# A change to a kernel

A Trainium2 kernel in raw Bass. Each change is traced through the code before it is run; then its result is given, and at the end why.

## The inputs

From the reference program:

~~~python
kernel_name = 'mk_xattn_seq_d2_seqx_r2_2a613f'
~~~

The reference program's inputs, by name, type and shape:

~~~text
x: float32 [2, 2048, 512]
ctx_1024: float32 [2, 77, 512]
mask_BxSxS2_ik0: int32 [2, 2048, 77]
L0_xattn_Wq: float32 [512, 512]
L0_xattn_bq: float32 [512]
L0_xattn_Wk: float32 [512, 512]
L0_xattn_bk: float32 [512]
L0_xattn_Wv: float32 [512, 512]
L0_xattn_bv: float32 [512]
L1_xattn_W_qkv: float32 [1536, 512]
L1_xattn_b_qkv: float32 [1536]
L1_xattn_W_o: float32 [512, 512]
L1_xattn_b_o: float32 [512]
L1_xattn_ln_gamma: float32 [512]
L1_xattn_ln_beta: float32 [512]
~~~

## The kernel

This version passes the check below. Parts that the changes do not touch are left out, as marked.

~~~python
from contextlib import ExitStack
import concourse.bass as bass
from concourse import mybir
F32 = mybir.dt.float32
F32R = mybir.dt.float32r
I32 = mybir.dt.int32
ALU = mybir.AluOpType
ACT = mybir.ActivationFunctionType
AX_X = mybir.AxisListType.X
BATCH, SEQ, DIM, KEYS = 2, 2048, 512, 77
HEADS = 16
HEAD_DIM = DIM // HEADS
P = 128
CH = DIM // P
GROUP_HEADS = P // HEAD_DIM
TILES = 4
BLOCK = TILES * P
BLOCKS = BATCH * SEQ // BLOCK
UNITS = BLOCKS * CH
GCOLS = GROUP_HEADS * KEYS
KC = 3
KROWS = -(-GCOLS // KC)
KSTART = [min(c * KROWS, GCOLS - KROWS) for c in range(KC)]
NEG = -1000000000.0
LN_EPS = 1e-05
SCALE = 1.0 / float(HEAD_DIM) ** 0.5
TURN = 2 * CH
FIRST = TURN
TURNS = 2
LOOP_END = FIRST + TURN * TURNS
SP_TURNS = 2
OUT_SHARE = [5, 5, 5, 8, 7, 8, 7, 3, 3, 3, 3, 3]
STEPS = UNITS + 2
LAST = BLOCKS - 1
def xattn_kernel(nc, xT, x, mask, ctxT, w0k, w0q, w0v, w1q, w1k, w1v, w1o, cols, rows, out):
    with ExitStack() as ctx:
        def sb(name, shape, dt=F32, stack=ctx):
            return stack.enter_context(nc.sbuf_tensor(name, shape, dt))
        def sem(name):
            return ctx.enter_context(nc.semaphore(name))
        with ExitStack() as prep:
            raw1 = sb("raw1", [P, CH, DIM], F32, prep)
            v1_h = sb("v1_h", [KEYS, BATCH, DIM], F32R, prep)
            v1_l = sb("v1_l", [KEYS, BATCH, DIM], F32R, prep)
            ctxT_sb = sb("ctxT_sb", [P, CH, BATCH * KEYS], F32, prep)
            v1T = sb("v1T", [P, CH, BATCH * KEYS], F32, prep)
            v0T = sb("v0T", [P, CH, BATCH * KEYS], F32, prep)
            raw3 = sb("raw3", [P, CH, DIM], F32, prep)
            v0o = sb("v0o", [KEYS, BATCH, DIM], F32, prep)
            raw0 = sb("raw0", [P, CH, DIM], F32, prep)
            k0T = sb("k0T", [P, CH, BATCH * KEYS], F32, prep)
            k1T = sb("k1T", [P, CH, BATCH * KEYS], F32, prep)
            bq0_wide = sb("bq0_wide", [P, CH, P], F32, prep)
            bo_sb = sb("bo_sb", [P, DIM], F32, prep)
            sb("unused", [P, 408], F32, prep)
            raw2 = sb("raw2", [P, CH, DIM], F32, prep)
        ct_h = sb("ct_h", [P, 2, CH, BLOCK], F32R)
        ct_l = sb("ct_l", [P, 2, CH, BLOCK], F32R)
        pt_h = sb("pt_h", [KROWS, KC, BLOCK], F32R)
        pt_l = sb("pt_l", [KROWS, KC, BLOCK], F32R)
        prob = sb("prob", [P, 2, TILES, GCOLS])
# ... lines 62 to 71 left out
        v0_l = sb("v0_l", [KEYS, BATCH, DIM], F32R)
        kd_h = sb("kd_h", [P, BATCH, CH, GCOLS], F32R)
        kd_l = sb("kd_l", [P, BATCH, CH, GCOLS], F32R)
        vd_h = sb("vd_h", [KROWS, BATCH, CH, KC, P], F32R)
        vd_l = sb("vd_l", [KROWS, BATCH, CH, KC, P], F32R)
        cols_sb = sb("cols_sb", [P, 6, CH])
        rows_sb = sb("rows_sb", [P, 2, DIM])
        bk1_scaled = sb("bk1_scaled", [P, CH])
        ident = sb("ident", [P, P])
        minus_half = sb("minus_half", [P, TILES])
        x_raw = sb("x_raw", [P, CH, BLOCK])
        x_h = sb("x_h", [P, CH, BLOCK], F32R)
        x_l = sb("x_l", [P, CH, BLOCK], F32R)
        mask_sb = sb("mask_sb", [P, TILES, KEYS], I32)
        n0 = sb("n0", [P, TILES, KEYS])
        m0 = sb("m0", [P, TILES, KEYS])
        e0 = sb("e0", [P, TILES, KEYS])
        stat0 = sb("stat0", [P, 3, TILES])
        p0_h = sb("p0_h", [KEYS, 2, BLOCK], F32R)
        p0_l = sb("p0_l", [KEYS, 2, BLOCK], F32R)
        q_h = sb("q_h", [P, 2, BLOCK], F32R)
        q_l = sb("q_l", [P, 2, BLOCK], F32R)
        mx = sb("mx", [P, 2, TILES, GROUP_HEADS])
        sm = sb("sm", [P, 2, TILES, GROUP_HEADS])
        rc = sb("rc", [P, 2, TILES, GROUP_HEADS])
        bn6 = sb("bn6", [P, TILES, 6])
        both = sb("both", [P, TILES, 3])
        diff = sb("diff", [P, TILES])
# ... lines 100 to 102 left out
        rs = sb("rs", [P, TILES])
        nb = sb("nb", [P, TILES])
        bank = [ctx.enter_context(nc.psum_tensor(f"bank{n}", [P, 512], F32)) for n in range(8)]
        last_out = [bank[7], bank[1], bank[2], bank[6]]
        ps_q, ps_s, ps_t, ps_pv, ps_out, ps_0 = bank[0], bank[1:3], bank[3:5], bank[5], bank[6], bank[7]
        ld_ctx, ld_cols, ld_rows = sem("ld_ctx"), sem("ld_cols"), sem("ld_rows")
        ld_w0k, ld_w0q, ld_w0v, ld_w1q = [sem("ld_w0k0"), sem("ld_w0k1")], [sem("ld_w0q0"), sem("ld_w0q1")], sem("ld_w0v"), sem("ld_w1q")
        ld_w1k, ld_w1v, ld_w1o = sem("ld_w1k"), sem("ld_w1v"), sem("ld_w1o")
        ld_xT, ld_mask, ld_bo = sem("ld_xT"), sem("ld_mask"), sem("ld_bo")
        ld_x = [sem(f"ld_x{t}") for t in range(TILES)]
        vd_placed = sem("vd_placed")
        stored = [sem(f"stored{t}") for t in range(TILES)]
        mm_k0T, mm_a0, mm_c0, mm_v0T = sem("mm_k0T"), sem("mm_a0"), sem("mm_c0"), sem("mm_v0T")
        mm_v0, mm_u, mm_k1T, mm_v1T, mm_v1 = sem("mm_v0"), sem("mm_u"), sem("mm_k1T"), sem("mm_v1T"), sem("mm_v1")
        k0T_ready, v0T_ready, k1T_ready, v1T_ready = sem("k0T_ready"), sem("v0T_ready"), sem("k1T_ready"), sem("v1T_ready")
        wq_h_ready, wo_h_ready, u_h_ready, v1_h_ready = sem("wq_h_ready"), sem("wo_h_ready"), sem("u_h_ready"), sem("v1_h_ready")
        bk1_ready = sem("bk1_ready")
        a0_ready, c0_ready, bq0_ready, u_ready, v0o_ready = sem("a0_ready"), sem("c0_ready"), sem("bq0_ready"), sem("u_ready"), sem("v0o_ready")
        v0_h_ready, v0_ready, kd_h_ready, kd_ready = sem("v0_h_ready"), sem("v0_ready"), sem("kd_h_ready"), sem("kd_ready")
        v1_ready, wq_ready, wo_ready = sem("v1_ready"), sem("wq_ready"), sem("wo_ready")
        ident_zero, ident_ready, kd_zero, vd_zero, const_ready = sem("ident_zero"), sem("ident_ready"), sem("kd_zero"), sem("vd_zero"), sem("const_ready")
        q_done, s_done, t_done, pv_done, out_done = sem("q_done"), sem("s_done"), sem("t_done"), sem("pv_done"), sem("out_done")
        l0_done, p0t_done = sem("l0_done"), sem("p0t_done")
        qh_ready, exp_done, pth_ready, cth_ready = sem("qh_ready"), sem("exp_done"), sem("pth_ready"), sem("cth_ready")
        xh_ready, exp0_done, p0h_ready, z_done = sem("xh_ready"), sem("exp0_done"), sem("p0h_ready"), sem("z_done")
        ql_ready, max_done, sum_done, rcp_done = sem("ql_ready"), sem("max_done"), sem("sum_done"), sem("rcp_done")
        ptl_ready, ctl_ready, y_done, bn_done, nb_done = sem("ptl_ready"), sem("ctl_ready"), sem("y_done"), sem("bn_done"), sem("nb_done")
        last_gamma_done, last_beta_done = sem("last_gamma_done"), sem("last_beta_done")
        both_done, diff_done, within_done, between_done, var_done = sem("both_done"), sem("diff_done"), sem("within_done"), sem("between_done"), sem("var_done")
        neg0_done, kept0_done = sem("neg0_done"), sem("kept0_done")
        add0_done, sel0_done, max0_done, sub0_done = sem("add0_done"), sem("sel0_done"), sem("max0_done"), sem("sub0_done")
        sum0_done, rcp0_done, prob0_done, p0l_ready = sem("sum0_done"), sem("rcp0_done"), sem("prob0_done"), sem("p0l_ready")
        prob_done, xl_ready = sem("prob_done"), sem("xl_ready")
        rs_done, gamma_done, beta_done = sem("rs_done"), sem("gamma_done"), sem("beta_done")
        def units(i, k):
            return TURN * i + k
        def tiles(i, k, t):
            return TILES * TURN * i + TILES * k + t
        def chunks(i, k, c):
            return KC * TURN * i + KC * k + c
        def blocks(i, b):
            return 2 * i + b
        def wait(eng, semaphore, count):
            if not (type(count) is int and count <= 0):
                eng.wait_ge(semaphore, count)
        def unit_exists(i, k):
            return type(i) is not int or 0 <= k < UNITS
        def block_exists(i, b):
            return type(i) is not int or 0 <= b < BLOCKS
        def run(eng, step):
            for k in range(FIRST):
                step(0, k)
            with eng.Fori(0, TURNS) as i:
                for k in range(FIRST, FIRST + TURN):
                    step(i, k)
            for k in range(LOOP_END, STEPS):
                step(0, k)
        def part3(a_h, a_l, b_h, b_l):
            return ((a_h, b_h), (a_l, b_h), (a_h, b_l))
        def f32(ap):
            return ap.bitcast(F32)
        def wide(ap, n):
            return ap.unsqueeze(2).to_broadcast([ap.shape[0], ap.shape[1], n])
        block = ctx.enter_context(nc.Block())
        @block.sync
        def _(sp):
            sp.dma_start(ctxT_sb[:], ctxT.rearrange("(c p) k -> p c k", p=P)).then_inc(ld_ctx, 16)
            for raw, w, loaded in ((raw0, w0k, ld_w0k), (raw1, w0q, ld_w0q)):
                for h in range(2):
                    own = slice(h * DIM // 2, (h + 1) * DIM // 2)
                    sp.dma_start(raw[:, :, own], w.rearrange("(c p) e -> p c e", p=P)[:, :, own]).then_inc(loaded[h], 16)
            sp.dma_start(x_raw[:].rearrange("p c t -> p (c t)"), xT[0, 0]).then_inc(ld_xT, 16)
            sp.dma_start(raw3[:], w0v.rearrange("(c p) e -> p c e", p=P)).then_inc(ld_w0v, 16)
            sp.dma_start(raw2[:], w1q.rearrange("(c p) e -> p c e", p=P)).then_inc(ld_w1q, 16)
            sp.wait_ge(mm_k0T, 2)
            sp.dma_start(raw0[:], w1k.rearrange("(c p) e -> p c e", p=P)).then_inc(ld_w1k, 16)
            sp.wait_ge(mm_a0, 2)
            sp.dma_start(raw1[:], w1v.rearrange("(c p) e -> p c e", p=P)).then_inc(ld_w1v, 16)
            sp.wait_ge(mm_v0T, 2)
            sp.dma_start(raw3[:], w1o.rearrange("(c p) e -> p c e", p=P)).then_inc(ld_w1o, 16)
            def next_inputs(i, b):
                if not block_exists(i, b + 1):
                    return
                j = i + (b + 1) // 2
                wait(sp, xl_ready, CH * blocks(i, b + 1))
                wait(sp, sel0_done, blocks(i, b + 1))
                sp.dma_start(x_raw[:].rearrange("p c t -> p (c t)"), xT[(b + 1) % 2, j]).then_inc(ld_xT, 16)
                sp.dma_start(mask_sb[:].rearrange("p t k -> p (t k)"), mask[(b + 1) % 2, j]).then_inc(ld_mask, 16)
            def load_rows(i, b, t):
                if not block_exists(i, b):
                    return
                wait(sp, stored[t], 16 * blocks(i, b))
                sp.dma_start(y[:, t, :], x[b % 2, TILES * (i + b // 2) + t]).then_inc(ld_x[t], 16)
            def store(i, b):
                if not block_exists(i, b):
                    return
                for t in range(TILES):
                    wait(sp, beta_done, TILES * blocks(i, b) + t + 1)
                    sp.dma_start(out[b % 2, i + b // 2, t], y[:, t, :]).then_inc(stored[t], 16)
                    if t > 0:
                        load_rows(i, b + 1, t - 1)
                load_rows(i, b + 1, TILES - 1)
            next_inputs(0, 0)
            sp.wait_ge(vd_zero, 2)
            for part, blocks_of, ready in ((v1_h, vd_h, v1_h_ready), (v1_l, vd_l, v1_ready)):
                sp.wait_ge(ready, BATCH)
                for c in range(KC):
                    done = KSTART[c] if c == 0 else KSTART[c - 1] + KROWS
                    while done < KSTART[c] + KROWS:
# ... lines 212 to 219 left out
                        done += m
            sp.wait_ge(mm_u, BATCH)
            sp.wait_ge(wq_ready, CH)
            for t in range(TILES):
                load_rows(0, 0, t)
            next_inputs(0, 1)
            with sp.Fori(0, SP_TURNS) as i:
                for b in (2, 3):
                    next_inputs(i, b)
                    store(i, b - 2)
            for b in range(2 + 2 * SP_TURNS, BLOCKS + 1):
                next_inputs(0, b)
                store(0, b - 2)
            for t, (semaphore, count) in enumerate(((beta_done, TILES * LAST + 1), (last_beta_done, 1),
                                                    (beta_done, TILES * LAST + 2), (last_beta_done, 2))):
                sp.wait_ge(semaphore, count)
                sp.dma_start(out[LAST % 2, LAST // 2, t], y[:, t, :]).then_inc(stored[t], 16)
            for t in range(TILES):
                sp.wait_ge(stored[t], 16 * BLOCKS)
        @block.gpsimd
        def _(pool):
            def x_rest(i, b, c):
                if not block_exists(i, b):
                    return
                wait(pool, xh_ready, CH * blocks(i, b) + c + 1)
                nc.gpsimd.tensor_tensor(x_l[:, c], x_raw[:, c], f32(x_h[:, c]), ALU.subtract).then_inc(xl_ready, 1)
            nc.gpsimd.memset(ident[:], 0.0).then_inc(ident_zero, 1)
            pool.wait_ge(ident_zero, 1)
            nc.gpsimd.affine_select(out=ident[:], in_=ident[:], compare_op=ALU.not_equal, fill=1.0, base=0,
                                    pattern=[[-1, P]], channel_multiplier=1).then_inc(ident_ready, 1)
            nc.gpsimd.memset(minus_half[:], -0.5).then_inc(const_ready, 1)
            for part in (kd_h, kd_l):
                nc.gpsimd.memset(f32(part[:]), 0.0).then_inc(kd_zero, 1)
            for c in range(CH):
                x_rest(0, 0, c)
            for part in (vd_h, vd_l):
                nc.gpsimd.memset(f32(part[:]), 0.0).then_inc(vd_zero, 1)
            def wo_rest(c):
                pool.wait_ge(wo_h_ready, c + 1)
                nc.gpsimd.tensor_tensor(wo_l[:, c], raw3[:, c], f32(wo_h[:, c]), ALU.subtract).then_inc(wo_ready, 1)
            def scale_probs(i, k, t):
                if not unit_exists(i, k):
                    return
                wait(pool, rcp_done, tiles(i, k, t) + 1)
                ap = prob[:, k % 2, t].rearrange("p (h k) -> p h k", k=KEYS)
                nc.gpsimd.tensor_tensor(ap, ap, wide(rc[:, k % 2, t], KEYS), ALU.mult).then_inc(prob_done, 1)
            def root(i, b, h):
                if not block_exists(i, b):
                    return
                own = slice(2 * h, 2 * h + 2)
                wait(pool, var_done, 2 * blocks(i, b) + h + 1)
                nc.gpsimd.tensor_tensor(rs[:, own], ve[:, own], minus_half[:, own], ALU.pow).then_inc(rs_done, 1)
            def affine(i, b, t):
                if not block_exists(i, b):
                    return
                m = TILES * blocks(i, b) + t
                wait(pool, z_done, m + 1)
                nc.gpsimd.tensor_tensor(y[:, t], y[:, t], rows_sb[:, 0], ALU.mult).then_inc(gamma_done, 1)
                wait(pool, gamma_done, m + 1)
                nc.gpsimd.tensor_tensor(y[:, t], y[:, t], rows_sb[:, 1], ALU.add).then_inc(beta_done, 1)
            def step(i, k):
                g, b = k % CH, k // CH
                scale_probs(i, k - 1, 3)
                if type(i) is int and k == 1:
                    wo_rest(0)
                if g == 3:
                    x_rest(i, b + 1, 2)
                    x_rest(i, b + 1, 3)
                if g == 0:
                    affine(i, b - 2, 0)
                scale_probs(i, k, 0)
                if type(i) is int and k == 1:
                    wo_rest(1)
                if g == 1:
                    affine(i, b - 2, 2)
                scale_probs(i, k, 1)
                if type(i) is int and k == 1:
                    wo_rest(2)
                if g == 3:
                    root(i, b - 1, 0)
                if g == 0:
                    root(i, b - 2, 1)
                    affine(i, b - 2, 1)
                scale_probs(i, k, 2)
                if type(i) is int and k == 1:
                    wo_rest(3)
                if g == 2:
                    x_rest(i, b + 1, 0)
                    x_rest(i, b + 1, 1)
                if g == 1:
                    affine(i, b - 2, 3)
            pool.wait_ge(ld_rows, 16)
            pool.wait_ge(const_ready, 1)
            run(pool, step)
            root(0, LAST, 0)
            root(0, LAST, 1)
            for n, t in enumerate((0, 2)):
                m = TILES * LAST
                pool.wait_ge(z_done, m + t + 1)
                nc.gpsimd.tensor_tensor(y[:, t], y[:, t], rows_sb[:, 0], ALU.mult).then_inc(gamma_done, 1)
                pool.wait_ge(gamma_done, m + n + 1)
                nc.gpsimd.tensor_tensor(y[:, t], y[:, t], rows_sb[:, 1], ALU.add).then_inc(beta_done, 1)
        @block.scalar
        def _(act):
            act.dma_start(cols_sb[:].rearrange("p a c -> p (a c)"), cols).then_inc(ld_cols, 16)
            act.dma_start(mask_sb[:].rearrange("p t k -> p (t k)"), mask[0, 0]).then_inc(ld_mask, 16)
            flat = rows.rearrange("(o n) -> o n", o=1)
            act.dma_start(bo_sb[:], flat[:, 2 * DIM:3 * DIM].to_broadcast([P, DIM])).then_inc(ld_bo, 16)
            act.dma_start(rows_sb[:].rearrange("p a d -> p (a d)"),
                          flat[:, 0:2 * DIM].to_broadcast([P, 2 * DIM])).then_inc(ld_rows, 16)
            def leave(banks, made, to, bias, ready, scale=1.0):
                for c in range(CH):
                    act.wait_ge(made, c // 2 + 1)
                    src = banks[c // 2][:, 0:2 * BATCH * KEYS].rearrange("p (e k) -> p e k", e=2)[:, c % 2]
                    nc.scalar.activation(to[:, c], src, ACT.Identity, bias=bias[:, c:c + 1], scale=scale).then_inc(ready, 1)
            def round_x(i, b, first, last):
                if not block_exists(i, b):
                    return
                wait(act, ld_xT, 16 * (blocks(i, b) + 1))
                wait(act, q_done, CH * blocks(i, b))
                for c in range(first, last):
                    nc.scalar.activation(x_h[:, c], x_raw[:, c], ACT.Copy).then_inc(xh_ready, 1)
            def exp0(i, b):
                if not block_exists(i, b):
                    return
                wait(act, sub0_done, blocks(i, b) + 1)
                wait(act, p0t_done, blocks(i, b))
                nc.scalar.activation(e0[:], m0[:], ACT.Exp).then_inc(exp0_done, 1)
            def round_p0(i, b):
                if not block_exists(i, b):
                    return
                wait(act, p0t_done, blocks(i, b) + 1)
                nc.scalar.activation(p0_h[:, b % 2], ps_0[0:KEYS, :], ACT.Copy).then_inc(p0h_ready, 1)
            def round_q(i, k):
                if not unit_exists(i, k):
                    return
                wait(act, q_done, units(i, k) + 1)
                nc.scalar.activation(q_h[:, k % 2], ps_q[:], ACT.Identity,
                                     bias=cols_sb[:, 3, k % CH:k % CH + 1]).then_inc(qh_ready, 1)
            act.wait_ge(ld_cols, 16)
            leave(bank[1:3], mm_k0T, k0T, cols_sb[:, 1], k0T_ready)
# ... lines 361 to 368 left out
            def round_u(b):
                act.wait_ge(mm_u, b + 1)
                nc.scalar.activation(u_h[:, b], bank[5 + b][0:KEYS, :], ACT.Copy).then_inc(u_h_ready, 1)
# ... lines 372 to 374 left out
            def exps(i, k, t):
                if not unit_exists(i, k):
                    return
                wait(act, max_done, tiles(i, k, t) + 1)
                for h in range(GROUP_HEADS):
                    own = slice(h * KEYS, (h + 1) * KEYS)
                    e = nc.scalar.activation(prob[:, k % 2, t, own], ps_s[t % 2][:, own], ACT.Exp, bias=mx[:, k % 2, t, h:h + 1])
                e.then_inc(exp_done, 1)
            def round_pt(i, k, c):
                if not unit_exists(i, k):
                    return
                wait(act, t_done, chunks(i, k, c) + 1)
                nc.scalar.activation(pt_h[:, c], ps_t[c % 2][0:KROWS, :], ACT.Copy).then_inc(pth_ready, 1)
            def round_ct(i, k):
                if not unit_exists(i, k):
                    return
                wait(act, pv_done, units(i, k) + 1)
                nc.scalar.activation(ct_h[:, k // CH % 2, k % CH], ps_pv[:], ACT.Copy).then_inc(cth_ready, 1)
            def normalise(i, b, t):
                if not block_exists(i, b):
                    return
                wait(act, nb_done, 2 * blocks(i, b) + t // 2 + 1)
                nc.scalar.activation(y[:, t], y[:, t], ACT.Identity, bias=nb[:, t:t + 1],
                                     scale=rs[:, t:t + 1]).then_inc(z_done, 1)
            def step(i, k):
                g, b = k % CH, k // CH
                round_pt(i, k - 2, 2)
                exps(i, k, 0)
                if type(i) is int and k == 0:
                    round_u(1)
                if g == 0:
                    normalise(i, b - 2, 1)
                if g == 3:
                    round_p0(i, b + 1)
                if g == 1:
                    normalise(i, b - 2, 2)
                exps(i, k, 1)
                round_ct(i, k - 2)
                if g == 1:
                    normalise(i, b - 2, 3)
                    exp0(i, b + 1)
                round_pt(i, k - 1, 0)
                if type(i) is int and k == 0:
                    leave(bank[5:7], mm_v1T, v1T, cols_sb[:, 5], v1T_ready)
                exps(i, k, 2)
                round_q(i, k + 1)
                if type(i) is int and k == 0:
                    for v in range(BATCH):
                        act.wait_ge(mm_v1, v + 1)
                        nc.scalar.activation(v1_h[:, v], bank[5 + v][0:KEYS, :], ACT.Copy).then_inc(v1_h_ready, 1)
                round_pt(i, k - 1, 1)
                if g == 2:
                    round_x(i, b + 1, 0, 2)
                exps(i, k, 3)
                if type(i) is int and k == 0:
                    act.wait_ge(ld_w1o, 16)
                    for c in range(CH):
                        nc.scalar.activation(wo_h[:, c], raw3[:, c], ACT.Copy).then_inc(wo_h_ready, 1)
                if g == 2:
                    round_x(i, b + 1, 2, CH)
                if g == 3:
                    normalise(i, b - 1, 0)
# ... lines 437 to 440 left out
        def _(dve):
            def layer0_scores(i, b):
# ... lines 443 to 447 left out
                nc.vector.tensor_tensor(m0[:], ps_0[:, 0:TILES * KEYS].rearrange("p (t k) -> p t k", k=KEYS),
                                        c0[:, v].unsqueeze(1).to_broadcast([P, TILES, KEYS]), ALU.add).then_inc(add0_done, 1)
                wait(dve, ld_mask, 16 * (n + 1))
                nc.vector.tensor_scalar(n0[:], mask_sb[:], 0.0, NEG, ALU.is_equal, ALU.mult).then_inc(neg0_done, 1)
                wait(dve, add0_done, n + 1)
                wait(dve, neg0_done, n + 1)
                nc.vector.scalar_tensor_tensor(out=m0[:], in0=n0[:], scalar=0.0, in1=m0[:],
                                               op0=ALU.is_equal, op1=ALU.mult).then_inc(kept0_done, 1)
                wait(dve, kept0_done, n + 1)
                nc.vector.tensor_tensor(m0[:], m0[:], n0[:], ALU.add).then_inc(sel0_done, 1)
            def layer0_shift(i, b):
                if not block_exists(i, b):
                    return
                n = blocks(i, b)
                wait(dve, sel0_done, n + 1)
                nc.vector.reduce_max(stat0[:, 0], m0[:], AX_X).then_inc(max0_done, 1)
                wait(dve, max0_done, n + 1)
                nc.vector.tensor_tensor(m0[:], m0[:], wide(stat0[:, 0], KEYS), ALU.subtract).then_inc(sub0_done, 1)
            def layer0_probs(i, b):
                if not block_exists(i, b):
                    return
                n = blocks(i, b)
                wait(dve, exp0_done, n + 1)
                nc.vector.reduce_sum(stat0[:, 1], e0[:], AX_X).then_inc(sum0_done, 1)
                wait(dve, sum0_done, n + 1)
                nc.vector.reciprocal(stat0[:, 2], stat0[:, 1]).then_inc(rcp0_done, 1)
                wait(dve, rcp0_done, n + 1)
                nc.vector.tensor_tensor(e0[:], e0[:], wide(stat0[:, 2], KEYS), ALU.mult).then_inc(prob0_done, 1)
            def p0_rest(i, b):
                if not block_exists(i, b):
                    return
                wait(dve, p0h_ready, blocks(i, b) + 1)
                nc.vector.tensor_tensor(p0_l[:, b % 2], ps_0[0:KEYS, :], f32(p0_h[:, b % 2]),
                                        ALU.subtract).then_inc(p0l_ready, 1)
            def q_rest(i, k):
                if not unit_exists(i, k):
                    return
                wait(dve, qh_ready, units(i, k) + 1)
                nc.vector.scalar_tensor_tensor(out=q_l[:, k % 2], in0=ps_q[:], scalar=cols_sb[:, 3, k % CH:k % CH + 1],
                                               in1=f32(q_h[:, k % 2]), op0=ALU.add, op1=ALU.subtract).then_inc(ql_ready, 1)
            dve.wait_ge(ld_cols, 16)
            nc.vector.tensor_copy(bq0_wide[:], wide(cols_sb[:, 0], P)).then_inc(bq0_ready, 1)
            nc.vector.tensor_scalar(bk1_scaled[:], cols_sb[:, 4], SCALE, None, ALU.mult).then_inc(bk1_ready, 1)
            for h in range(2):
                dve.wait_ge(mm_a0, h + 1)
# ... lines 493 to 496 left out
            dve.wait_ge(c0_ready, 1)
            layer0_scores(0, 0)
            layer0_shift(0, 0)
            for c in range(CH):
                dve.wait_ge(wq_h_ready, c + 1)
                nc.vector.tensor_tensor(wq_l[:, c], raw2[:, c], f32(wq_h[:, c]), ALU.subtract).then_inc(wq_ready, 1)
            layer0_probs(0, 0)
            dve.wait_ge(kd_zero, 2)
            dve.wait_ge(k1T_ready, CH)
            for h in range(GROUP_HEADS):
                own, at = slice(h * HEAD_DIM, (h + 1) * HEAD_DIM), slice(h * KEYS, (h + 1) * KEYS)
                nc.vector.tensor_copy(kd_h[own, :, :, at],
                                      k1T[own].rearrange("p c (b k) -> p b c k", b=BATCH)).then_inc(kd_h_ready, 1)
            for h in range(GROUP_HEADS):
                own, at = slice(h * HEAD_DIM, (h + 1) * HEAD_DIM), slice(h * KEYS, (h + 1) * KEYS)
                dve.wait_ge(kd_h_ready, h + 1)
                nc.vector.tensor_tensor(kd_l[own, :, :, at], k1T[own].rearrange("p c (b k) -> p b c k", b=BATCH),
                                        f32(kd_h[own, :, :, at]), ALU.subtract).then_inc(kd_ready, 1)
            def u_rest(b):
                dve.wait_ge(u_h_ready, b + 1)
                nc.vector.tensor_tensor(u_l[:, b], bank[5 + b][0:KEYS, :], f32(u_h[:, b]), ALU.subtract).then_inc(u_ready, 1)
            u_rest(0)
            p0_rest(0, 0)
            dve.wait_ge(ld_bo, 16)
            for b in range(BATCH):
                dve.wait_ge(mm_v0, b + 1)
                nc.vector.tensor_tensor(v0o[:, b], bank[3 + b][0:KEYS, :], bo_sb[0:KEYS], ALU.add).then_inc(v0o_ready, 1)
            q_rest(0, 0)
            def largest(i, k, t):
                if not unit_exists(i, k):
                    return
                wait(dve, s_done, tiles(i, k, t) + 1)
                nc.vector.reduce_max(mx[:, k % 2, t], ps_s[t % 2][:, 0:GCOLS].rearrange("p (h k) -> p h k", k=KEYS),
                                     AX_X, negate=True).then_inc(max_done, 1)
            def inverse_sums(i, k, t):
                if not unit_exists(i, k):
                    return
                wait(dve, exp_done, tiles(i, k, t) + 1)
                nc.vector.reduce_sum(sm[:, k % 2, t], prob[:, k % 2, t].rearrange("p (h k) -> p h k", k=KEYS),
                                     AX_X).then_inc(sum_done, 1)
                wait(dve, sum_done, tiles(i, k, t) + 1)
                nc.vector.reciprocal(rc[:, k % 2, t], sm[:, k % 2, t]).then_inc(rcp_done, 1)
            def pt_rest(i, k, c):
                if not unit_exists(i, k):
                    return
                wait(dve, pth_ready, chunks(i, k, c) + 1)
                nc.vector.tensor_tensor(pt_l[:, c], ps_t[c % 2][0:KROWS, :], f32(pt_h[:, c]),
                                        ALU.subtract).then_inc(ptl_ready, 1)
            def ct_rest(i, k):
                if not unit_exists(i, k):
                    return
                wait(dve, cth_ready, units(i, k) + 1)
                nc.vector.tensor_tensor(ct_l[:, k // CH % 2, k % CH], ps_pv[:], f32(ct_h[:, k // CH % 2, k % CH]),
                                        ALU.subtract).then_inc(ctl_ready, 1)
            def residual(i, b, t):
                if not block_exists(i, b):
                    return
                m = TILES * blocks(i, b) + t
                wait(dve, out_done, m + 1)
                wait(dve, ld_x[t], 16 * (blocks(i, b) + 1))
                ps = last_out[t] if type(i) is int and b == LAST else ps_out
                nc.vector.tensor_tensor(y[:, t], ps[:], y[:, t], ALU.add).then_inc(y_done, 1)
            def statistics(i, b, t):
                if not block_exists(i, b):
                    return
                m = TILES * blocks(i, b) + t
                wait(dve, y_done, m + 1)
                nc.vector.bn_stats(bn6[:, t], y[:, t]).then_inc(bn_done, 1)
            def variance(i, b, h):
                if not block_exists(i, b):
                    return
                n, own = 2 * blocks(i, b) + h, slice(2 * h, 2 * h + 2)
                wait(dve, bn_done, 2 * (n + 1))
                nc.vector.tensor_tensor(both[:, own], bn6[:, own, 0:3], bn6[:, own, 3:6], ALU.add).then_inc(both_done, 1)
                nc.vector.tensor_tensor(diff[:, own], bn6[:, own, 1], bn6[:, own, 4], ALU.subtract).then_inc(diff_done, 1)
                wait(dve, both_done, n + 1)
                nc.vector.tensor_scalar(within[:, own], both[:, own, 2], 1.0 / DIM, LN_EPS,
                                        ALU.mult, ALU.add).then_inc(within_done, 1)
                wait(dve, diff_done, n + 1)
                nc.vector.scalar_tensor_tensor(out=between[:, own], in0=diff[:, own], scalar=0.25, in1=diff[:, own],
                                               op0=ALU.mult, op1=ALU.mult).then_inc(between_done, 1)
                wait(dve, within_done, n + 1)
                wait(dve, between_done, n + 1)
                nc.vector.tensor_tensor(ve[:, own], within[:, own], between[:, own], ALU.add).then_inc(var_done, 1)
            def offset(i, b, h):
                if not block_exists(i, b):
                    return
                own = slice(2 * h, 2 * h + 2)
                wait(dve, rs_done, 2 * blocks(i, b) + h + 1)
                nc.vector.scalar_tensor_tensor(out=nb[:, own], in0=both[:, own, 1], scalar=-0.5, in1=rs[:, own],
                                               op0=ALU.mult, op1=ALU.mult).then_inc(nb_done, 1)
            def step(i, k):
                g, b = k % CH, k // CH
                largest(i, k, 0)
                if type(i) is int and k == 0:
                    u_rest(1)
                if g == 0:
                    residual(i, b - 2, 3)
                inverse_sums(i, k - 1, 3)
                pt_rest(i, k - 2, 2)
                if g == 0:
                    statistics(i, b - 2, 3)
                if g == 1:
                    layer0_scores(i, b + 1)
                largest(i, k, 1)
                if g == 2:
                    residual(i, b - 1, 1)
                inverse_sums(i, k, 0)
                if type(i) is int and k == 0:
                    for v in range(BATCH):
                        dve.wait_ge(v0o_ready, v + 1)
                        nc.vector.tensor_copy(v0_h[:, v], v0o[:, v]).then_inc(v0_h_ready, 1)
                    for v in range(BATCH):
                        dve.wait_ge(v0_h_ready, v + 1)
                        nc.vector.tensor_tensor(v0_l[:, v], v0o[:, v], f32(v0_h[:, v]), ALU.subtract).then_inc(v0_ready, 1)
                if g == 0:
                    variance(i, b - 2, 1)
                if g == 1:
                    layer0_shift(i, b + 1)
                if g == 2:
                    statistics(i, b - 1, 1)
                if g == 3:
                    p0_rest(i, b + 1)
                largest(i, k, 2)
                inverse_sums(i, k, 1)
                ct_rest(i, k - 2)
                pt_rest(i, k - 1, 0)
                if g == 1:
                    layer0_probs(i, b + 1)
                if g == 2:
                    variance(i, b - 1, 0)
                if g == 3:
                    offset(i, b - 1, 0)
                if g == 1 and b <= LAST:
                    residual(i, b - 1, 0)
                if g == 2:
                    residual(i, b - 1, 2)
                q_rest(i, k + 1)
                largest(i, k, 3)
                if type(i) is int and k == 0:
                    for v in range(BATCH):
                        dve.wait_ge(v1_h_ready, v + 1)
                        nc.vector.tensor_tensor(v1_l[:, v], bank[5 + v][0:KEYS, :], f32(v1_h[:, v]), ALU.subtract).then_inc(v1_ready, 1)
                inverse_sums(i, k, 2)
                pt_rest(i, k - 1, 1)
                if g == 0:
                    offset(i, b - 2, 1)
                if g == 1 and b <= LAST:
                    statistics(i, b - 1, 0)
                if g == 2:
                    statistics(i, b - 1, 2)
            def last_affine(t, n):
                dve.wait_ge(z_done, TILES * LAST + t + 1)
                nc.vector.tensor_tensor(y[:, t], y[:, t], rows_sb[:, 0], ALU.mult).then_inc(last_gamma_done, 1)
                dve.wait_ge(last_gamma_done, n + 1)
                nc.vector.tensor_tensor(y[:, t], y[:, t], rows_sb[:, 1], ALU.add).then_inc(last_beta_done, 1)
            run(dve, step)
            for h in range(2):
                for t in (2 * h, 2 * h + 1):
                    residual(0, LAST, t)
                if h == 1:
                    offset(0, LAST, 0)
                for t in (2 * h, 2 * h + 1):
                    statistics(0, LAST, t)
                variance(0, LAST, h)
            last_affine(1, 0)
            offset(0, LAST, 1)
            last_affine(3, 1)
        @block.tensor
        def _(pe):
            def project(banks, weights, moving, made, loaded):
                for e in range(CH):
                    if e % 2 == 0:
                        pe.wait_ge(loaded[e // 2], 16)
                    for c in range(CH):
                        mm = nc.tensor.matmul(banks[e // 2][:, (e % 2) * BATCH * KEYS:(e % 2 + 1) * BATCH * KEYS],
                                              weights[:, c, e * P:(e + 1) * P], moving[:, c],
                                              start=(c == 0), stop=(c == CH - 1))
                    if e % 2:
                        mm.then_inc(made, 1)
            def to_rows(banks, src, made):
                for b in range(BATCH):
                    for e in range(CH):
                        mm = nc.tensor.transpose(banks[b][0:KEYS, e * P:(e + 1) * P],
                                                 src[:, e, b * KEYS:(b + 1) * KEYS], ident[:])
                    mm.then_inc(made, 1)
# ... lines 683 to 694 left out
            def transpose0(i, b):
                if not block_exists(i, b):
                    return
                wait(pe, prob0_done, blocks(i, b) + 1)
                for t in range(TILES):
                    mm = nc.tensor.transpose(ps_0[0:KEYS, t * P:(t + 1) * P], e0[:, t], ident[:])
                mm.then_inc(p0t_done, 1)
            def query(i, k, first, last):
# ... lines 703 to 708 left out
                for m in range(first, last):
                    if m < 2 * CH:
                        c = m // 2
                        if g == 0 and m % 2 == 0:
                            wait(pe, xh_ready, CH * blocks(i, b) + c + 1)
                        w, v = (wq_h, wq_l)[m % 2][:, c, own], x_h[:, c]
                    elif m < 3 * CH:
                        c = m - 2 * CH
                        if g == 0:
                            wait(pe, xl_ready, CH * blocks(i, b) + c + 1)
                        w, v = wq_h[:, c, own], x_l[:, c]
                    else:
# ... lines 721 to 726 left out
            def scores(i, k, t):
                if not unit_exists(i, k):
                    return
                b, g = k // CH, k % CH
                if t == 0:
                    wait(pe, ql_ready, units(i, k) + 1)
                wait(pe, exp_done, tiles(i, k, t) - 1)
                own = slice(t * P, (t + 1) * P)
                for m, (w, v) in enumerate(part3(q_h[:, k % 2, own], q_l[:, k % 2, own], kd_h[:, b % 2, g], kd_l[:, b % 2, g])):
                    mm = nc.tensor.matmul(ps_s[t % 2][:, 0:GCOLS], w, v, start=(m == 0), stop=(m == 2))
                mm.then_inc(s_done, 1)
            def transposes(i, k, c):
                if not unit_exists(i, k):
                    return
                if c == 0:
                    wait(pe, prob_done, tiles(i, k, TILES))
                wait(pe, ptl_ready, chunks(i, k, c) - (0, 2, 1)[c])
                for t in range(TILES):
                    mm = nc.tensor.transpose(ps_t[c % 2][0:KROWS, t * P:(t + 1) * P],
                                             prob[:, k % 2, t, KSTART[c]:KSTART[c] + KROWS], ident[:])
                mm.then_inc(t_done, 1)
# ... lines 748 to 758 left out
            def output(i, b, first, last):
                if not block_exists(i, b):
                    return
                for n in range(first, last):
                    t, m = divmod(n, 3 * CH + 3)
                    own = slice(t * P, (t + 1) * P)
                    if m == 0:
                        wait(pe, y_done, TILES * blocks(i, b) + t)
                    if m < 3:
                        w, v = part3(p0_h[:, b % 2, own], p0_l[:, b % 2, own], v0_h[:, b % 2], v0_l[:, b % 2])[m]
                    else:
                        c = m // 3 - 1
                        if t == 0 and m == 3 * CH:
                            wait(pe, ctl_ready, CH * (blocks(i, b) + 1))
                        w, v = part3(ct_h[:, b % 2, c, own], ct_l[:, b % 2, c, own], wo_h[:, c], wo_l[:, c])[m % 3]
                    mm = nc.tensor.matmul(ps_out[:], w, v, start=(m == 0), stop=(m == 3 * CH + 2))
                    if m == 3 * CH + 2:
                        mm.then_inc(out_done, 1)
            def last_output(first, last, tiles_of=range(TILES)):
                wait(pe, ctl_ready, CH * LAST + last)
                for t in tiles_of:
                    own = slice(t * P, (t + 1) * P)
                    if first == 0:
                        if last_out[t] is ps_out:
                            wait(pe, y_done, TILES * LAST)
                        for m, (w, v) in enumerate(part3(p0_h[:, LAST % 2, own], p0_l[:, LAST % 2, own], v0_h[:, LAST % 2], v0_l[:, LAST % 2])):
                            nc.tensor.matmul(last_out[t][:], w, v, start=(m == 0), stop=False)
# ... lines 786 to 808 left out
            def fold(b, first, last):
                for c in range(first, last):
                    mm = nc.tensor.matmul(bank[5 + b][0:KEYS, :], v0T[:, c, b * KEYS:(b + 1) * KEYS], raw2[:, c],
                                          start=(c == 0), stop=(c == CH - 1))
                if last == CH:
                    mm.then_inc(mm_u, 1)
# ... lines 815 to 820 left out
            fold(1, 0, 2)
            pe.wait_ge(kd_ready, GROUP_HEADS)
            def step(i, k):
                g, b = k % CH, k // CH
                def part(t):
                    if type(i) is int and b == LAST + 1:
                        if g == 0:
                            last_output(0, 2, [t])
                        elif t == 0:
                            last_output(2, 3)
                    elif g == 0:
                        layer0(i, b + 1, t)
                    else:
                        s = TILES * (g - 1) + t
                        output(i, b - 1, sum(OUT_SHARE[:s]), sum(OUT_SHARE[:s + 1]))
                if type(i) is int and k == CH + 1:
                    pe.wait_ge(v0_ready, BATCH)
                    pe.wait_ge(wo_ready, CH)
                scores(i, k, 0)
                if type(i) is int and k == 0:
                    fold(1, 2, CH)
                query(i, k + 1, 0, 5)
                context(i, k - 2, 1)
                part(0)
                scores(i, k, 1)
                context(i, k - 2, 2)
                query(i, k + 1, 5, 10)
                transposes(i, k - 1, 0)
                if type(i) is int and k == 0:
                    pe.wait_ge(u_ready, BATCH)
                    project(bank[5:7], raw1, ctxT_sb, mm_v1T, [ld_w1v, ld_w1v])
                part(1)
                scores(i, k, 2)
                query(i, k + 1, 10, 15)
                transposes(i, k - 1, 1)
                part(2)
                if type(i) is int and k == 0:
                    pe.wait_ge(v1T_ready, CH)
                    to_rows(bank[5:7], v1T, mm_v1)
                scores(i, k, 3)
                transposes(i, k - 1, 2)
                if type(i) is int and k == 1:
                    pe.wait_ge(vd_placed, 16 * 12)
                context(i, k - 1, 0)
                part(3)
                if g == 2:
                    transpose0(i, b + 1)
            run(pe, step)
            last_output(3, CH)
def kernel(**inputs):
# ... lines 871 to 873 left out
    def arr(name):
        return np.asarray(inputs[name])
# ... lines 876 to 891 left out
    aps = {n[3:]: nc.dram_tensor(n, a.shape, mybir.dt.from_np(a.dtype), kind="ExternalInput").ap() for n, a in arrays.items()}
    out = nc.dram_tensor("out_0", (BATCH, SEQ, DIM), F32, kind="ExternalOutput").ap()
# ... lines 894 to 898 left out
~~~

## The check

Each version is built for the chip and then run in the instruction-level simulator with its race detector on. The run must end, and the outputs must be finite and agree with the reference within bounds. A version can fail by a data race, a semaphore race, a deadlock, NaN or inf, wrong values, a read of memory that it has not written, or a refusal by the build. The simulator fills memory that was never written with NaN and refuses most reads of bytes that still belong to an earlier tile.

## Change 1, to the kernel above

~~~diff
--- before.py
+++ after.py
@@ -47,9 +47,9 @@
             v0T = sb("v0T", [P, CH, BATCH * KEYS], F32, prep)
             raw3 = sb("raw3", [P, CH, DIM], F32, prep)
             v0o = sb("v0o", [KEYS, BATCH, DIM], F32, prep)
+            k1T = sb("k1T", [P, CH, BATCH * KEYS], F32, prep)
+            k0T = sb("k0T", [P, CH, BATCH * KEYS], F32, prep)
             raw0 = sb("raw0", [P, CH, DIM], F32, prep)
-            k0T = sb("k0T", [P, CH, BATCH * KEYS], F32, prep)
-            k1T = sb("k1T", [P, CH, BATCH * KEYS], F32, prep)
             bq0_wide = sb("bq0_wide", [P, CH, P], F32, prep)
             bo_sb = sb("bo_sb", [P, DIM], F32, prep)
             sb("unused", [P, 408], F32, prep)
@@ -80,6 +80,7 @@
         ident = sb("ident", [P, P])
         minus_half = sb("minus_half", [P, TILES])
         x_raw = sb("x_raw", [P, CH, BLOCK])
+        last_y = x_raw
         x_h = sb("x_h", [P, CH, BLOCK], F32R)
         x_l = sb("x_l", [P, CH, BLOCK], F32R)
         mask_sb = sb("mask_sb", [P, TILES, KEYS], I32)
@@ -110,6 +111,7 @@
         ld_w1k, ld_w1v, ld_w1o = sem("ld_w1k"), sem("ld_w1v"), sem("ld_w1o")
         ld_xT, ld_mask, ld_bo = sem("ld_xT"), sem("ld_mask"), sem("ld_bo")
         ld_x = [sem(f"ld_x{t}") for t in range(TILES)]
+        ld_last = sem("ld_last")
         vd_placed = sem("vd_placed")
         stored = [sem(f"stored{t}") for t in range(TILES)]
         mm_k0T, mm_a0, mm_c0, mm_v0T = sem("mm_k0T"), sem("mm_a0"), sem("mm_c0"), sem("mm_v0T")
@@ -147,6 +149,8 @@
                 eng.wait_ge(semaphore, count)
         def unit_exists(i, k):
             return type(i) is not int or 0 <= k < UNITS
+        def is_last(i, b):
+            return type(i) is int and b == LAST
         def block_exists(i, b):
             return type(i) is not int or 0 <= b < BLOCKS
         def run(eng, step):
@@ -189,7 +193,7 @@
                 sp.dma_start(x_raw[:].rearrange("p c t -> p (c t)"), xT[(b + 1) % 2, j]).then_inc(ld_xT, 16)
                 sp.dma_start(mask_sb[:].rearrange("p t k -> p (t k)"), mask[(b + 1) % 2, j]).then_inc(ld_mask, 16)
             def load_rows(i, b, t):
-                if not block_exists(i, b):
+                if not block_exists(i, b) or is_last(i, b):
                     return
                 wait(sp, stored[t], 16 * blocks(i, b))
                 sp.dma_start(y[:, t, :], x[b % 2, TILES * (i + b // 2) + t]).then_inc(ld_x[t], 16)
@@ -229,11 +233,16 @@
                     store(i, b - 2)
             for b in range(2 + 2 * SP_TURNS, BLOCKS + 1):
                 next_inputs(0, b)
+                if b == BLOCKS:
+                    sp.wait_ge(xl_ready, CH * BLOCKS)
+                    sp.wait_ge(xh_ready, CH * BLOCKS)
+                    last_x = x[LAST % 2, TILES * (LAST // 2):TILES * (LAST // 2 + 1)]
+                    sp.dma_start(last_y[:], last_x.rearrange("t p d -> p t d")).then_inc(ld_last, 16)
                 store(0, b - 2)
             for t, (semaphore, count) in enumerate(((beta_done, TILES * LAST + 1), (last_beta_done, 1),
-                                                    (beta_done, TILES * LAST + 2), (last_beta_done, 2))):
+                                                    (last_beta_done, 2), (last_beta_done, 3))):
                 sp.wait_ge(semaphore, count)
-                sp.dma_start(out[LAST % 2, LAST // 2, t], y[:, t, :]).then_inc(stored[t], 16)
+                sp.dma_start(out[LAST % 2, LAST // 2, t], last_y[:, t, :]).then_inc(stored[t], 16)
             for t in range(TILES):
                 sp.wait_ge(stored[t], 16 * BLOCKS)
         @block.gpsimd
@@ -313,12 +322,11 @@
             run(pool, step)
             root(0, LAST, 0)
             root(0, LAST, 1)
-            for n, t in enumerate((0, 2)):
-                m = TILES * LAST
-                pool.wait_ge(z_done, m + t + 1)
-                nc.gpsimd.tensor_tensor(y[:, t], y[:, t], rows_sb[:, 0], ALU.mult).then_inc(gamma_done, 1)
-                pool.wait_ge(gamma_done, m + n + 1)
-                nc.gpsimd.tensor_tensor(y[:, t], y[:, t], rows_sb[:, 1], ALU.add).then_inc(beta_done, 1)
+            m = TILES * LAST
+            pool.wait_ge(z_done, m + 1)
+            nc.gpsimd.tensor_tensor(last_y[:, 0], last_y[:, 0], rows_sb[:, 0], ALU.mult).then_inc(gamma_done, 1)
+            pool.wait_ge(gamma_done, m + 1)
+            nc.gpsimd.tensor_tensor(last_y[:, 0], last_y[:, 0], rows_sb[:, 1], ALU.add).then_inc(beta_done, 1)
         @block.scalar
         def _(act):
             act.dma_start(cols_sb[:].rearrange("p a c -> p (a c)"), cols).then_inc(ld_cols, 16)
@@ -394,7 +402,8 @@
                 if not block_exists(i, b):
                     return
                 wait(act, nb_done, 2 * blocks(i, b) + t // 2 + 1)
-                nc.scalar.activation(y[:, t], y[:, t], ACT.Identity, bias=nb[:, t:t + 1],
+                rows_of = (last_y if is_last(i, b) else y)[:, t]
+                nc.scalar.activation(rows_of, rows_of, ACT.Identity, bias=nb[:, t:t + 1],
                                      scale=rs[:, t:t + 1]).then_inc(z_done, 1)
             def step(i, k):
                 g, b = k % CH, k // CH
@@ -503,25 +512,26 @@
             layer0_probs(0, 0)
             dve.wait_ge(kd_zero, 2)
             dve.wait_ge(k1T_ready, CH)
-            for h in range(GROUP_HEADS):
-                own, at = slice(h * HEAD_DIM, (h + 1) * HEAD_DIM), slice(h * KEYS, (h + 1) * KEYS)
-                nc.vector.tensor_copy(kd_h[own, :, :, at],
-                                      k1T[own].rearrange("p c (b k) -> p b c k", b=BATCH)).then_inc(kd_h_ready, 1)
-            for h in range(GROUP_HEADS):
-                own, at = slice(h * HEAD_DIM, (h + 1) * HEAD_DIM), slice(h * KEYS, (h + 1) * KEYS)
-                dve.wait_ge(kd_h_ready, h + 1)
-                nc.vector.tensor_tensor(kd_l[own, :, :, at], k1T[own].rearrange("p c (b k) -> p b c k", b=BATCH),
-                                        f32(kd_h[own, :, :, at]), ALU.subtract).then_inc(kd_ready, 1)
+            def spread_keys(b):
+                at = [(slice(h * HEAD_DIM, (h + 1) * HEAD_DIM), slice(h * KEYS, (h + 1) * KEYS)) for h in range(GROUP_HEADS)]
+                own = slice(b * KEYS, (b + 1) * KEYS)
+                for rows_of, cols_of in at:
+                    nc.vector.tensor_copy(kd_h[rows_of, b, :, cols_of], k1T[rows_of, :, own]).then_inc(kd_h_ready, 1)
+                for h, (rows_of, cols_of) in enumerate(at):
+                    dve.wait_ge(kd_h_ready, GROUP_HEADS * b + h + 1)
+                    nc.vector.tensor_tensor(kd_l[rows_of, b, :, cols_of], k1T[rows_of, :, own],
+                                            f32(kd_h[rows_of, b, :, cols_of]), ALU.subtract).then_inc(kd_ready, 1)
+            spread_keys(0)
             def u_rest(b):
                 dve.wait_ge(u_h_ready, b + 1)
                 nc.vector.tensor_tensor(u_l[:, b], bank[5 + b][0:KEYS, :], f32(u_h[:, b]), ALU.subtract).then_inc(u_ready, 1)
             u_rest(0)
             p0_rest(0, 0)
+            q_rest(0, 0)
             dve.wait_ge(ld_bo, 16)
             for b in range(BATCH):
                 dve.wait_ge(mm_v0, b + 1)
                 nc.vector.tensor_tensor(v0o[:, b], bank[3 + b][0:KEYS, :], bo_sb[0:KEYS], ALU.add).then_inc(v0o_ready, 1)
-            q_rest(0, 0)
             def largest(i, k, t):
                 if not unit_exists(i, k):
                     return
@@ -553,15 +563,18 @@
                     return
                 m = TILES * blocks(i, b) + t
                 wait(dve, out_done, m + 1)
-                wait(dve, ld_x[t], 16 * (blocks(i, b) + 1))
-                ps = last_out[t] if type(i) is int and b == LAST else ps_out
-                nc.vector.tensor_tensor(y[:, t], ps[:], y[:, t], ALU.add).then_inc(y_done, 1)
+                if is_last(i, b):
+                    dve.wait_ge(ld_last, 16)
+                else:
+                    wait(dve, ld_x[t], 16 * (blocks(i, b) + 1))
+                ps, rows_of = (last_out[t], last_y[:, t]) if is_last(i, b) else (ps_out, y[:, t])
+                nc.vector.tensor_tensor(rows_of, ps[:], rows_of, ALU.add).then_inc(y_done, 1)
             def statistics(i, b, t):
                 if not block_exists(i, b):
                     return
                 m = TILES * blocks(i, b) + t
                 wait(dve, y_done, m + 1)
-                nc.vector.bn_stats(bn6[:, t], y[:, t]).then_inc(bn_done, 1)
+                nc.vector.bn_stats(bn6[:, t], (last_y if is_last(i, b) else y)[:, t]).then_inc(bn_done, 1)
             def variance(i, b, h):
                 if not block_exists(i, b):
                     return
@@ -589,6 +602,7 @@
                 g, b = k % CH, k // CH
                 largest(i, k, 0)
                 if type(i) is int and k == 0:
+                    spread_keys(1)
                     u_rest(1)
                 if g == 0:
                     residual(i, b - 2, 3)
@@ -647,9 +661,9 @@
                     statistics(i, b - 1, 2)
             def last_affine(t, n):
                 dve.wait_ge(z_done, TILES * LAST + t + 1)
-                nc.vector.tensor_tensor(y[:, t], y[:, t], rows_sb[:, 0], ALU.mult).then_inc(last_gamma_done, 1)
+                nc.vector.tensor_tensor(last_y[:, t], last_y[:, t], rows_sb[:, 0], ALU.mult).then_inc(last_gamma_done, 1)
                 dve.wait_ge(last_gamma_done, n + 1)
-                nc.vector.tensor_tensor(y[:, t], y[:, t], rows_sb[:, 1], ALU.add).then_inc(last_beta_done, 1)
+                nc.vector.tensor_tensor(last_y[:, t], last_y[:, t], rows_sb[:, 1], ALU.add).then_inc(last_beta_done, 1)
             run(dve, step)
             for h in range(2):
                 for t in (2 * h, 2 * h + 1):
@@ -661,7 +675,8 @@
                 variance(0, LAST, h)
             last_affine(1, 0)
             offset(0, LAST, 1)
-            last_affine(3, 1)
+            last_affine(2, 1)
+            last_affine(3, 2)
         @block.tensor
         def _(pe):
             def project(banks, weights, moving, made, loaded):
@@ -833,6 +848,8 @@
                     else:
                         s = TILES * (g - 1) + t
                         output(i, b - 1, sum(OUT_SHARE[:s]), sum(OUT_SHARE[:s + 1]))
+                if type(i) is int and k == CH:
+                    pe.wait_ge(kd_ready, BATCH * GROUP_HEADS)
                 if type(i) is int and k == CH + 1:
                     pe.wait_ge(v0_ready, BATCH)
                     pe.wait_ge(wo_ready, CH)
~~~

### Trace

1. The diff in order.
 - Prep layout: `k1T`, `k0T` move ahead of `raw0`.
 - `last_y = x_raw`, semaphore `ld_last`, helper `is_last`.
 - SP: `load_rows` skips block 7; at `b == BLOCKS` one DMA fills `last_y`; the last stores read `last_y` with new waits.
 - Pool: the last affine covers tile 0 only.
 - ACT: `normalise` picks `last_y` for block 7.
 - DVE: `spread_keys(0)` before the loop, `spread_keys(1)` in step 0; `q_rest(0, 0)` moves above the `v0o` adds; `residual`, `statistics`, `last_affine` use `last_y`; affine tiles are 1, 2, 3.
 - PE: a second `kd_ready` wait at k = 4.

2. Prep addresses, bytes per partition. raw1 0-8192, v1_h to 12288, v1_l to 16384, ctxT_sb to 18848, v1T to 21312, v0T to 23776, raw3 to 31968, v0o to 36064. New: k1T 36064-38528, k0T to 40992, raw0 to 49184. The three sizes sum as before, so bq0_wide still starts at 49184 and raw2 at 54912. Later tensors reuse this: ct_h 0-16384, ct_l to 32768, pt_h to 38912, pt_l to 45056, prob to 54912. Total space is unchanged.

3. k1T now lies under `pt_h[:, 1]` (34816-36864) and `pt_h[:, 2]` (36864-38912), and its last reader has moved into DVE step 0. Can ACT write pt_h first? `round_pt(0, 0, 1)` runs in ACT step 1 and waits on `t_done` of 2. PE's `transposes(0, 0, ...)` waits `prob_done` of 4; Pool's fourth needs `rcp_done` of 4; that comes from `inverse_sums(0, 0, 3)` in DVE step 1, behind `spread_keys(1)` in the same queue. The Trainium skill states that VectorE is strict FIFO, so the k1T reads are over. The chain closes it for chunk 1, and chunk 2 comes later.

4. Would leaving k1T at its old address have mattered? The old place 46720-49184 sits under prob tiles 1 to 3 of slot 0, which `exps(0, 0, 1)` to `exps(0, 0, 3)` write in step 0. The move therefore takes the lengthened life out of prob's way.

5. raw0 now reaches 49184, into prob slot 0 (from 45056). Its second contents, w1k, feed the k1 projection. The first prob write, `exps(0, 0, 0)`, waits `max_done`, hence `s_done` of 1, hence `scores(0, 0, 0)`. PE passed `kd_ready` of 4 before that, and DVE produced it after `k1T_ready` of 4, which follows `mm_k1T`. The reads and the w1k DMA are ordered before the write. k0T (38528-40992) lies under the end of pt_h and pt_l chunk 0, first written in steps 1 and 2; the key products that use k0T precede `layer0_scores(0, 0)`, which DVE reaches after `c0_ready`.

6. Counts for kd. GROUP_HEADS = 4. `spread_keys(0)` brings `kd_h_ready` and `kd_ready` to 4, with waits 1..4; `spread_keys(1)` brings them to 8, with waits `4 * 1 + h + 1` = 5..8. Shapes are [32, 4, 77] on both sides. PE's early wait for 4 covers b = 0. Does any matmul read `kd_*[:, 1]` before 8? `scores` uses b = k // 4, so k = 4 is the first, and `pe.wait_ge(kd_ready, BATCH * GROUP_HEADS)` stands before `scores(i, k, 0)` at k = 4, which is in the static prologue (FIRST = 8). DVE writes of the b = 1 half overlap PE reads of the b = 0 half, contiguous and disjoint in the free dimension. The zero fill was waited for with `kd_zero` of 2. The two SBUF inputs of each subtract start in the same quadrant.

7. Moving `q_rest(0, 0)` up: does its `qh_ready` depend on v0o? Among others, query needs xh, xl and `wq_ready`, and the last is issued earlier by DVE. `v0o_ready` is waited for by DVE in the printed code. The tails of PE and ACT preludes are partly left out (query and its place too); no printed line makes a cycle. Banks 3 and 4, read by the v0o adds, are next written by `transposes(0, 0, ...)`, which needs `prob_done` of 4, after those adds.

8. The alias. x_raw and last_y are [128, 4, 512] F32. BLOCKS = 8, LAST = 7. SP's static tail runs b = 6, 7, 8. `next_inputs(0, 6)` loads block 7 into x_raw; calls for b = 7 and 8 return. At b = 8, SP waits `xl_ready` 32 and `xh_ready` 32: all Pool and ACT reads of block 7's x_raw. PE reads x_h and x_l, and x_raw in `layer0` at k = 24, ahead of the `q_done` of 28 that `round_x` for block 7 waits for. `xh_ready` of 32 also implies that the xT DMA landed. The new DMA overwrites safely.

9. Can those waits hang SP? `x_rest(0, 7, ...)` is at k = 26 and 27, `round_x` at k = 26. SP arrives after `store(0, 5)`, whose beta values come at k = 28 and 29. The counts are already coming without anything from behind the wait.

10. Source slice: `x[1, 12:16]` gives [4, P, 512], rearranged to p t d; the old form used x[1, 12 + t]. Rows match. Skipping `load_rows(…, 7, t)` removes `ld_x` increments to 128, and `residual` for block 7 waits `ld_last` 16 instead. Blocks up to 6 still get `ld_x` 16 * 7 = 112.

11. Does any step handle block 7 with a register index? The loop runs k = 8..15, i = 0, 1, so real k stops at 23. Block 7's residuals come after `run`; at k = 33, `b <= LAST` is false. Thus `is_last` sees integers everywhere it matters. ACT's final normalise calls are in left-out lines, through the changed function.

12. Final sequence. DVE: residual 0, 1, statistics, variance 0; residual 2, 3, offset 0, statistics, variance 1; affine(1) waits z 30, met by `nb_done` 15. Offset 1 waits `rs_done` 16; Pool's `root(0, LAST, 1)` precedes its affine. Then affine(2) waits z 31, affine(3) waits z 32. `last_gamma_done` waits are 1, 2, 3. Pool: gamma 29, beta 29. SP stores tile 0 on `beta_done` 29 and tiles 1, 2, 3 on `last_beta_done` 1, 2, 3: each tile matches its increment. `stored[t]` reaches 7 + 1 increments, 128.

13. Operands: Pool touches only SBUF, DVE takes one PSUM input in `residual`, and the DMA goes DRAM to SBUF without a cast. Stores of block 6 read y, which nothing overwrites any more.

14. The riskiest new access is the k1T read in step 0 under pt_h, closed by the `rcp_done` to `prob_done` to `t_done` chain. Next is the DMA into x_raw, closed by the two waits for 32. No fault is found; remaining doubt rests on the left-out prelude order. The forecast is a pass.

Verdict before the run: it passes the check (chance of passing: 90 in 100).

### Result

The version passed the check.

## Why change 1 passed

A near version failed with a semaphore race:

~~~text
SemaphoreRace: DVE (I-3308) waits for semaphore $117 ld_x2 >= 112, which can be met by SP (I-325) (incremented it to 112) and also by SP (I-332) (incremented it to 128): on hardware the wait may pass after either.
~~~

From that version to this one:

~~~diff
--- before.py
+++ after.py
@@ -112,4 +112,5 @@
         ld_xT, ld_mask, ld_bo = sem("ld_xT"), sem("ld_mask"), sem("ld_bo")
         ld_x = [sem(f"ld_x{t}") for t in range(TILES)]
+        ld_last = sem("ld_last")
         vd_placed = sem("vd_placed")
         stored = [sem(f"stored{t}") for t in range(TILES)]
@@ -236,6 +237,6 @@
                     sp.wait_ge(xl_ready, CH * BLOCKS)
                     sp.wait_ge(xh_ready, CH * BLOCKS)
-                    for t in range(TILES):
-                        sp.dma_start(last_y[:, t, :], x[LAST % 2, TILES * (LAST // 2) + t]).then_inc(ld_x[t], 16)
+                    last_x = x[LAST % 2, TILES * (LAST // 2):TILES * (LAST // 2 + 1)]
+                    sp.dma_start(last_y[:], last_x.rearrange("t p d -> p t d")).then_inc(ld_last, 16)
                 store(0, b - 2)
             for t, (semaphore, count) in enumerate(((beta_done, TILES * LAST + 1), (last_beta_done, 1),
@@ -563,5 +564,8 @@
                 m = TILES * blocks(i, b) + t
                 wait(dve, out_done, m + 1)
-                wait(dve, ld_x[t], 16 * (blocks(i, b) + 1))
+                if is_last(i, b):
+                    dve.wait_ge(ld_last, 16)
+                else:
+                    wait(dve, ld_x[t], 16 * (blocks(i, b) + 1))
                 ps, rows_of = (last_out[t], last_y[:, t]) if is_last(i, b) else (ps_out, y[:, t])
                 nc.vector.tensor_tensor(rows_of, ps[:], rows_of, ALU.add).then_inc(y_done, 1)
~~~

The change could most easily have broken where block 7's rows are loaded into `last_y`. That load no longer writes `y[:, t]`, so it has no `stored[t]` wait; it waits only for `xl_ready` and `xh_ready` of 32. It is therefore free to run before `store(0, b - 2)` of block 6, while DVE has yet to pass its block-6 wait on `ld_x[2]`.

The near version raised `ld_x[t]` for that load. Its message shows the result: DVE waits `ld_x2 >= 112`, that is 16 * 7 for block 6, and SP increments to 112 and again to 128 with nothing ordering the second behind the wait or behind the increment to 112. The message names a wait that either of two increments can meet; such a wait is refused when the second is ordered neither after the wait nor after the increments that the wait counted.

Here the load increments its own `ld_last`, once, to 16, and `if is_last(i, b): dve.wait_ge(ld_last, 16)` reads it. `ld_x[t]` ends at 112. In the kernel before the change, `load_rows` for block 7 waited `stored[t]` of 112, which follows block 6's store and so its residual; that ordered the increment to 128 behind the wait for 112.

The Trainium skill's page on DMA also warns that DMAs in flight sharing a semaphore can fill each other's count.

On a chip. No chip run of this version is shown, and a pass in the simulator leaves that open.

The trace in hindsight. Step 10 decided it, with step 8: `ld_x` stops at 112 for block 6 and block 7 waits `ld_last` 16. Step 10 recounts these values rightly but does not say why a separate semaphore is needed, namely that the early load is unordered with the block-6 wait and with the increments which that wait counts.

Two steps are incomplete. Step 5 rightly says that raw0 now reaches into prob slot 0: the old raw0 (36064 to 44256) ended below 45056, so that overlap is new, and the chain in the step closes it. The step does not list all overlaps: pt_l chunk 0 ends at 40960, so the last 32 bytes of k0T (to 40992) lie under pt_l chunk 1, and raw0 from 40992 lies under pt_l chunks 1 and 2. Those chunks are written only after `transposes(0, 0, ...)`, which waits for `prob_done` of 4, so the same chain covers them. Step 4 does not answer its own question: `exps(0, 0, 1)` waits for `max_done` of 2, which DVE's `largest(0, 0, 1)` raises behind `spread_keys(1)` in the same queue, so that write would have come after the k1T reads at the old address too.

Steps 5, 7 and 11 rest partly on left-out prelude, `query` and final normalise lines; the pass settles those doubts for the simulator only.

To carry over. When a load moves to a new buffer and loses the wait that tied it to the old one, check whether its semaphore can now be raised before an earlier wait on the same semaphore has been passed, with nothing ordering it after the increments that the wait counts.
